# A change to a kernel

A Trainium2 kernel in raw Bass. Each change is traced through the code before it is run; then its result is given, and at the end why.

## The inputs

From the reference program:

~~~python
kernel_name = 'mk_lm_tower_d1_tok_ids1024_r4_67f6c7'
~~~

The reference program's inputs, by name, type and shape:

~~~text
x: int32 [64, 128]
L0_tok_domain_map: int32 [50257]
L0_tok_emb_table: float32 [50257, 256]
L0_tok_W_exp: float32 [8, 32, 256]
L0_tok_W_proj: float32 [8, 256, 32]
L0_attn_beta: float32 [16]
L0_attn_Wq: float32 [256, 256]
L0_attn_bq: float32 [256]
L0_attn_Wk: float32 [256, 256]
L0_attn_bk: float32 [256]
L0_attn_Wv: float32 [256, 256]
L0_attn_bv: float32 [256]
L0_attn_Wo: float32 [256, 256]
L0_attn_bo: float32 [256]
L0_ffn_Wg: float32 [256, 8]
L0_ffn_bg: float32 [8]
L0_ffn_We: float32 [256, 256]
L0_ffn_be: float32 [256]
~~~

## The kernel

This version passes the check below.

~~~python
import concourse.bass as bass
from concourse import mybir
from contextlib import ExitStack
FP32 = mybir.dt.float32
BF16 = mybir.dt.bfloat16
FP32R = mybir.dt.float32r
INT32 = mybir.dt.int32
ALU = mybir.AluOpType
ACT = mybir.ActivationFunctionType
AX = mybir.AxisListType
SEQ, BATCH = 64, 128
DIM = 256
VOCAB = 50257
N_DOM, EXPAND = 8, 32
HEADS, D_HEAD = 16, 16
DILATION = 4
N_EXP = 8
LN_EPS = 1e-5
TOKENS = SEQ * BATCH
TILE = 128
CHUNK = 2 * TILE
N_CHUNK = TOKENS // CHUNK
BLOCK = 32
BLOCKS = TILE // BLOCK
HALVES = DIM // 128
QUAD_HEADS = HEADS // 4
C_IDENT, C_MASK, C_SLOT, C_DOMAIN, C_END = 0, 128, 160, 164, 166
class Chunk:
    def __init__(self, offset, j=None):
        self.par = offset % 2
        self.quad = offset % 4
        self.k = offset if j is None else 4 * j + offset
        self.pair = offset // 2 if j is None else 2 * j + offset // 2
IDS_LAG, LAST_LAG = -2, 5
LOOP_FROM, LOOP_TO = 10, 30
def run_steps(engine, step):
    def peeled(n):
        step(lambda lag: Chunk(n - lag) if 0 <= n - lag < N_CHUNK else None)
    for n in range(LOOP_FROM):
        peeled(n)
    with engine.Fori(0, (LOOP_TO - LOOP_FROM) // 4) as j:
        for s in range(4):
            step(lambda lag: Chunk(LOOP_FROM + s - lag, j))
    for n in range(LOOP_TO, N_CHUNK + LAST_LAG):
        peeled(n)
def is_first(c):
    return isinstance(c.k, int) and c.k == 0
def wait_past(engine, sem, count):
    if not isinstance(count, int) or count > 0:
        engine.wait_ge(sem, count)
def at_most_all(count, per_chunk=1):
    return min(count, per_chunk * N_CHUNK) if isinstance(count, int) else count
def build_lm_tower(nc, ids, domain_map, emb_table, w_exp, w_proj, wq, wk, wv, wo, bo, wg, bg, we, be,
                   columns, consts, out):
    ctx = ExitStack()
    with ctx:
        def sb(name, shape, dt=FP32):
            return ctx.enter_context(nc.sbuf_tensor(name, shape, dt))
        def sem(name):
            return ctx.enter_context(nc.semaphore(name))
        const_sb = sb("const_sb", [128, C_END])
        ident = const_sb[:, C_IDENT:C_IDENT + 128]
        causal = const_sb[:, C_MASK:C_MASK + BLOCK]
        slot_mask = const_sb[:, C_SLOT:C_SLOT + 4]
        row_domain = const_sb[:, C_DOMAIN:C_DOMAIN + 2]
        ident_bf = sb("ident_bf", [128, 128], BF16)
        ones_bf = sb("ones_bf", [128, 128], BF16)
        w_exp_sb = sb("w_exp_sb", [128, HALVES, DIM])
        w_proj_sb = sb("w_proj_sb", [128, HALVES, DIM])
        wq_sb = sb("wq_sb", [128, HALVES, DIM])
        wk_sb = sb("wk_sb", [128, HALVES, DIM])
        wv_sb = sb("wv_sb", [128, HALVES, DIM])
        wo_sb = sb("wo_sb", [128, HALVES, DIM])
        wf_sb = sb("wf_sb", [128, HALVES, DIM + N_EXP])
        columns_sb = sb("columns_sb", [128, 4, HALVES])
        bq_sb, bk_sb, bv_sb, beta_sb = (columns_sb[:, n, :] for n in range(4))
        q_scale = sb("q_scale", [128, HALVES])
        q_bias = sb("q_bias", [128, HALVES])
        N_BIAS = 2 * DIM + N_EXP
        parts_of = {name: [sb(f"{name}_{part}", [128, HALVES, width], FP32R) for part in ("hi", "lo")]
                    for name, width in (("w_exp", DIM), ("w_proj", DIM), ("wq", DIM), ("wk", DIM), ("wv", DIM), ("wo", DIM), ("wf", DIM + N_EXP))}
        bias_row = sb("bias_row", [1, N_BIAS])
        bias_rest = sb("bias_rest", [1, N_BIAS])
        bias_rest2 = sb("bias_rest2", [1, N_BIAS])
        bo_sb = sb("bo_sb", [128, DIM])
        bias_parts = sb("bias_parts", [128, N_BIAS], BF16)
        minus_half = sb("minus_half", [128, 2])
        minus_one = sb("minus_one", [128, 2])
        eps = sb("eps", [128, 2])
        def pair(name, shape, dt=FP32):
            return [sb(f"{name}{p}", shape, dt) for p in range(2)]
        id_sb = pair("id_sb", [128, 2], INT32)
        dom_int = pair("dom_int", [128, 2], INT32)
        dom_bf = pair("dom_bf", [128, 2], BF16)
        def four(name, shape, dt=FP32):
            return [sb(f"{name}{p}", shape, dt) for p in range(4)]
        base = pair("base", [128, 2, DIM])
        base_hi = pair("base_hi", [128, HALVES, CHUNK], FP32R)
        base_lo = pair("base_lo", [128, HALVES, CHUNK], FP32R)
        dom_row = pair("dom_row", [128, CHUNK])
        expert_t = pair("expert_t", [128, HALVES, CHUNK])
        expert_hi = pair("expert_hi", [128, HALVES, CHUNK], FP32R)
        expert_lo = pair("expert_lo", [128, HALVES, CHUNK], FP32R)
        h1 = four("h1", [128, 2, DIM])
        h1_bo = four("h1_bo", [128, 2, DIM])
        xn1 = pair("xn1", [128, 2, DIM])
        xn1_hi = pair("xn1_hi", [128, HALVES, CHUNK], FP32R)
        xn1_lo = pair("xn1_lo", [128, HALVES, CHUNK], FP32R)
        q_t = pair("q_t", [128, HALVES, CHUNK])
        k_t = pair("k_t", [128, HALVES, CHUNK])
        k_slots = pair("k_slots", [128, HALVES, 4, CHUNK])
        v_diag = pair("v_diag", [128, 2, BLOCKS, 4, D_HEAD + 1, 4])
        scores = pair("scores", [128, 16, BLOCK])
        shifted = pair("shifted", [128, 16, BLOCK])
        probs = pair("probs", [128, 16, BLOCK])
        probs_t = [[sb(f"probs_t{p}{t}", [128, 16, BLOCK]) for t in range(2)] for p in range(2)]
        score_max = pair("score_max", [128, 16])
        prob_inv = pair("prob_inv", [128, 2, HEADS])
        context = pair("context", [128, 2, HEADS, D_HEAD])
        ctx_hi = pair("ctx_hi", [128, HALVES, CHUNK], FP32R)
        ctx_lo = pair("ctx_lo", [128, HALVES, CHUNK], FP32R)
        h2 = four("h2", [128, 2, DIM])
        xn2 = pair("xn2", [128, 2, DIM])
        xn2_hi = pair("xn2_hi", [128, HALVES, CHUNK], FP32R)
        xn2_lo = pair("xn2_lo", [128, HALVES, CHUNK], FP32R)
        out_sb = pair("out_sb", [128, 2, DIM])
        gate_max = pair("gate_max", [128, 2])
        gate_shift = pair("gate_shift", [128, 2, N_EXP])
        gate_exp = pair("gate_exp", [128, 2, N_EXP])
        gate_sum = pair("gate_sum", [128, 2])
        gate_best = pair("gate_best", [128, 2])
        ln = []
        for w in (1, 2):
            ln.append(dict(
                raw=pair(f"ln{w}_raw", [128, 2, 6]), stat=pair(f"ln{w}_stat", [128, 2, 2]),
                var=pair(f"ln{w}_var", [128, 2]), rstd=pair(f"ln{w}_rstd", [128, 2]),
                mr=pair(f"ln{w}_mr", [128, 2]), shift=pair(f"ln{w}_shift", [128, 2])))
        ps = ctx.enter_context(nc.psum_tensor("ps", [128, 8, 512], FP32))
        def halves(bank):
            return ps[:, bank, :].rearrange("p (a n) -> p a n", a=2)
        ps_ctx = ps[:, 0:2, 0:HEADS * (D_HEAD + 1)].rearrange("p t (m e) -> p t m e", m=HEADS)
        ps_bo = ps[:, 0, 0:DIM]
        ps_ctx_t, ps_xn2_t = halves(0), halves(1)
        ps_base_t, ps_attn = halves(2), halves(2)
        ps_k = halves(3)
        ps_scores = [ps[:, bank, :].rearrange("p (m t) -> p m t", t=BLOCK) for bank in (3, 2)]
        ps_ffn = ps[:, 4:6, 0:DIM + N_EXP]
        ps_dom, ps_expert = ps[:, 4, 0:CHUNK], halves(5)
        ps_v = halves(6)
        ps_wo_bv = ps[0:1, 6, 0:DIM]
        ps_q, ps_xn1_t, ps_tok = halves(7), halves(7), halves(7)
        s_consts, s_wexp, s_wproj, s_qkvw, s_wof, s_rows, s_columns = (
            sem(n) for n in ("consts_in", "wexp_in", "wproj_in", "qkv_weights_in", "wo_wffn_in", "bias_rows_in",
                             "columns_in"))
        s_passed = sem("passed")
        s_setup_v, s_setup_g, s_setup_a, s_setup_p = (sem(n) for n in ("setup_vector", "setup_pool", "setup_act",
                                                                       "setup_pe"))
        v_diag_cleared, weights_hi, weights_lo = (sem(n) for n in ("v_diag_cleared", "weights_hi", "weights_lo"))
        ids_in, base_in, dom_in, out_stored = ([sem(f"{n}{p}") for p in range(2)]
                                               for n in ("ids_in", "base_in", "dom_in", "out_stored"))
        dom_cast = sem("dom_cast")
        base_turned, dom_spread, expert_done, tok_done, xn1_turned = (
            sem(n) for n in ("base_turned", "dom_spread", "expert_done", "tok_done", "xn1_turned"))
        q_done, k_done, v_done, ctx_done, ctx_turned, attn_done, xn2_turned, ffn_done = (
            sem(n) for n in ("q_done", "k_done", "v_done", "ctx_done", "ctx_turned", "attn_done", "xn2_turned",
                             "ffn_done"))
        scores_done, scores_masked, max_done, scores_shifted, exp_done, probs_turned = (
                [sem(f"{n}{t}") for t in range(2)]
                for n in ("scores_done", "scores_masked", "max_done", "scores_shifted", "exp_done",
                          "probs_turned"))
        base_hi_saved, dom_saved, expert_hi_saved, xn1_saved, xn1_hi_saved, k_saved, q_saved, v_saved, ctx_hi_saved, xn2_saved, \
            xn2_hi_saved, gate_exp_done = (
                sem(n) for n in ("base_hi_saved", "dom_saved", "expert_hi_saved", "xn1_saved", "xn1_hi_saved", "k_saved", "q_saved",
                                 "v_saved", "ctx_hi_saved", "xn2_saved", "xn2_hi_saved", "gate_exp_done"))
        base_lo_saved, expert_masked, h1_saved, xn1_lo_saved, k_spread, inv_done, ctx_saved, ctx_lo_saved, h2_saved, xn2_lo_saved, gate_max_done, \
            gate_shifted, gate_sum_done, gate_ready, out_saved = (
                sem(n) for n in ("base_lo_saved", "expert_masked", "h1_saved", "xn1_lo_saved", "k_spread", "inv_done", "ctx_saved", "ctx_lo_saved",
                                 "h2_saved", "xn2_lo_saved", "gate_max_done", "gate_shifted", "gate_sum_done",
                                 "gate_ready", "out_saved"))
        ln_raw = [sem(f"ln{w}_raw_done") for w in (1, 2)]
        ln_stat = [sem(f"ln{w}_stat_done") for w in (1, 2)]
        expert_lo_saved, h1_bo_saved = sem("expert_lo_saved"), sem("h1_bo_saved")
        ln_var = [sem(f"ln{w}_var_done") for w in (1, 2)]
        ln_rstd = [sem(f"ln{w}_rstd_done") for w in (1, 2)]
        ln_mr = [sem(f"ln{w}_mr_done") for w in (1, 2)]
        ln_shift = [sem(f"ln{w}_shift_done") for w in (1, 2)]
        def stand_alone(engine, c):
            if not isinstance(c.k, int):
                engine.sem_inc(s_passed, 1)
        ids_by_chunk = ids.rearrange("(c p) t -> c p t", p=128)
        out_by_chunk = out.rearrange("(c t p) f -> c p t f", t=2, p=128)
        block = ctx.enter_context(nc.Block())
        @block.sync
        def _(sp):
            def load_ids(c):
                wait_past(sp, base_in[c.par], 32 * c.pair)
                wait_past(sp, dom_in[c.par], 32 * c.pair)
                stand_alone(sp, c)
                sp.dma_start(id_sb[c.par][:, :], ids_by_chunk[c.k]).then_inc(ids_in[c.par], 16)
            load_ids(Chunk(0))
            load_ids(Chunk(1))
            sp.dma_start(const_sb[:, :], consts).then_inc(s_consts, 16)
            sp.dma_start(columns_sb[:, :, :], columns).then_inc(s_columns, 16)
            sp.dma_start(w_exp_sb[:, :, :], w_exp.rearrange("(a p) m -> p a m", p=128)).then_inc(s_wexp, 16)
            sp.dma_start(w_proj_sb[:, :, :], w_proj.rearrange("(a p) m -> p a m", p=128)).then_inc(s_wproj, 16)
            sp.wait_ge(base_in[0], 32)
            for w, dst in ((wq, wq_sb), (wk, wk_sb), (wv, wv_sb)):
                sp.dma_start(dst[:, :, :], w.rearrange("(a p) m -> p a m", p=128)).then_inc(s_qkvw, 16)
            sp.dma_start(wo_sb[:, :, :], wo.rearrange("(a p) m -> p a m", p=128)).then_inc(s_wof, 16)
            sp.dma_start(wf_sb[:, :, 0:DIM], we.rearrange("(a p) m -> p a m", p=128)).then_inc(s_wof, 16)
            sp.dma_start(wf_sb[:, :, DIM:], wg.rearrange("(a p) m -> p a m", p=128)).then_inc(s_wof, 16)
            for b, at, n in ((bo, 0, DIM), (be, DIM, DIM), (bg, 2 * DIM, N_EXP)):
                sp.dma_start(bias_row[0:1, at:at + n], b.rearrange("(a n) -> a n", a=1)).then_inc(s_rows, 16)
            def step(chunk_of):
                if (c := chunk_of(IDS_LAG)) is not None:
                    load_ids(c)
                if (c := chunk_of(LAST_LAG)) is not None:
                    sp.wait_ge(out_saved, 2 * c.k + 2)
                    stand_alone(sp, c)
                    sp.dma_start(out_by_chunk[c.k], out_sb[c.par][:, :, :]).then_inc(out_stored[c.par], 16)
            run_steps(sp, step)
            for p in range(2):
                sp.wait_ge(out_stored[p], 16 * (N_CHUNK // 2))
        @block.gpsimd
        def _(pool):
            def gather(c):
                pool.wait_ge(ids_in[c.par], 16 * c.pair + 16)
                wait_past(pool, h1_saved, c.k - 1)
                wait_past(pool, dom_cast, c.k - 1)
                stand_alone(pool, c)
                for t in range(2):
                    pool.indirect_dma_start(base[c.par][:, t, :], None, emb_table,
                                            bass.IndirectOffsetOnAxis(id_sb[c.par][:, t:t + 1], 0))\
                        .then_inc(base_in[c.par], 16)
                for t in range(2):
                    pool.indirect_dma_start(dom_int[c.par][:, t:t + 1], None, domain_map,
                                            bass.IndirectOffsetOnAxis(id_sb[c.par][:, t:t + 1], 0))\
                        .then_inc(dom_in[c.par], 16)
            def cast_domains(c):
                pool.wait_ge(dom_in[c.par], 32 * c.pair + 32)
                wait_past(pool, dom_spread, c.k - 1)
                stand_alone(pool, c)
                pool.tensor_copy(dom_bf[c.par][:, :], dom_int[c.par][:, :]).then_inc(dom_cast, 1)
            def layernorm_scalars(w, c):
                L, p = ln[w], c.par
                pool.wait_ge(ln_stat[w], c.k + 1)
                wait_past(pool, xn1_saved if w == 0 else xn2_saved, c.k - 1)
                pool.tensor_tensor(L["var"][p][:, :], L["stat"][p][:, :, 1], eps[:, :], ALU.add)\
                    .then_inc(ln_var[w], 1)
                pool.wait_ge(ln_var[w], c.k + 1)
                pool.tensor_tensor(L["rstd"][p][:, :], L["var"][p][:, :], minus_half[:, :], ALU.pow)\
                    .then_inc(ln_rstd[w], 1)
                pool.wait_ge(ln_rstd[w], c.k + 1)
                pool.tensor_tensor(L["mr"][p][:, :], L["stat"][p][:, :, 0], L["rstd"][p][:, :], ALU.mult)\
                    .then_inc(ln_mr[w], 1)
                pool.wait_ge(ln_mr[w], c.k + 1)
                pool.tensor_tensor(L["shift"][p][:, :], L["mr"][p][:, :], minus_one[:, :], ALU.mult)\
                    .then_inc(ln_shift[w], 1)
            def save_expert_lo(c):
                pool.wait_ge(expert_hi_saved, c.k + 1)
                wait_past(pool, tok_done, c.k - 1)
                pool.tensor_tensor(expert_lo[c.par][:, :, :], expert_t[c.par][:, :, :],
                                   expert_hi[c.par][:, :, :].bitcast(FP32), ALU.subtract)\
                    .then_inc(expert_lo_saved, 1)
            def add_output_bias(c):
                pool.wait_ge(h1_saved, c.k + 1)
                if is_first(c):
                    pool.wait_ge(s_setup_a, 2)
                wait_past(pool, h2_saved, c.k - 3)
                pool.tensor_tensor(h1_bo[c.quad][:, :, :], h1[c.quad][:, :, :],
                                   bo_sb[:, :].unsqueeze(1).to_broadcast([128, 2, DIM]), ALU.add)\
                    .then_inc(h1_bo_saved, 1)
            def shift_scores(c, t):
                pool.wait_ge(max_done[t], c.k + 1)
                wait_past(pool, exp_done[t], c.k)
                pool.tensor_tensor(shifted[t][:, :, :], scores[t][:, :, :],
                                   score_max[t][:, :].unsqueeze(2).to_broadcast([128, 16, BLOCK]),
                                   ALU.subtract).then_inc(scores_shifted[t], 1)
            for tile, value in ((minus_half, -0.5), (minus_one, -1.0), (eps, LN_EPS)):
                pool.memset(tile[:, :], value).then_inc(s_setup_g, 1)
            pool.wait_ge(s_setup_g, 3)
            def step(chunk_of):
                if (c := chunk_of(4)) is not None:
                    shift_scores(c, 0)
                if (c := chunk_of(1)) is not None:
                    cast_domains(c)
                if (c := chunk_of(4)) is not None:
                    add_output_bias(c)
                    shift_scores(c, 1)
                if (c := chunk_of(2)) is not None:
                    layernorm_scalars(0, c)
                if (c := chunk_of(0)) is not None:
                    gather(c)
                if (c := chunk_of(1)) is not None:
                    save_expert_lo(c)
                if (c := chunk_of(5)) is not None:
                    layernorm_scalars(1, c)
            run_steps(pool, step)
        @block.scalar
        def _(act):
            act.wait_ge(s_columns, 16)
            act.activation(q_scale[:, :], beta_sb[:, :], ACT.Exp, scale=-1.0).then_inc(s_setup_a, 1)
            def round_weights(names, sbs, arrived, count):
                act.wait_ge(arrived, count)
                for name, w_sb in zip(names, sbs):
                    act.activation(parts_of[name][0][:, :, :], w_sb[:, :, :], ACT.Copy).then_inc(weights_hi, 1)
            round_weights(("w_exp",), (w_exp_sb,), s_wexp, 16)
            round_weights(("w_proj",), (w_proj_sb,), s_wproj, 16)
            def save_domains(c):
                act.wait_ge(dom_spread, c.k + 1)
                wait_past(act, expert_masked, c.k - 1)
                act.activation(dom_row[c.par][:, :], ps_dom, ACT.Copy).then_inc(dom_saved, 1)
            def normalise(w, c, src, dst, saved, turned):
                L, p = ln[w], c.par
                act.wait_ge(ln_shift[w], c.k + 1)
                wait_past(act, turned, c.k - 1)
                for t in range(2):
                    last = act.activation(dst[p][:, t, :], src[:, t, :], ACT.Identity,
                                          scale=L["rstd"][p][:, t:t + 1], bias=L["shift"][p][:, t:t + 1])
                last.then_inc(saved, 1)
            def save_hi(c, psum, hi, produced, saved, used):
                act.wait_ge(produced, c.k + 1)
                wait_past(act, used, c.k - 1)
                act.activation(hi[c.par][:, :, :], psum, ACT.Copy).then_inc(saved, 1)
            def save_expert_hi(c):
                act.wait_ge(expert_masked, c.k + 1)
                wait_past(act, tok_done, c.k - 1)
                act.activation(expert_hi[c.par][:, :, :], expert_t[c.par][:, :, :], ACT.Copy)\
                   .then_inc(expert_hi_saved, 1)
            def save_output_bias():
                act.wait_ge(s_setup_p, 2)
                act.activation(bo_sb[:, :], ps_bo, ACT.Copy).then_inc(s_setup_a, 1)
            def gate_exponentials(c):
                act.wait_ge(gate_shifted, c.k + 1)
                wait_past(act, gate_sum_done, c.k - 1)
                act.activation(gate_exp[c.par][:, :, :], gate_shift[c.par][:, :, :], ACT.Exp)\
                   .then_inc(gate_exp_done, 1)
            def save_k(c):
                act.wait_ge(k_done, c.k + 1)
                wait_past(act, k_spread, c.k - 1)
                for a in range(HALVES):
                    last = act.activation(k_t[c.par][:, a, :], ps_k[:, a, :], ACT.Identity,
                                          bias=bk_sb[:, a:a + 1])
                last.then_inc(k_saved, 1)
            def save_q(c):
                act.wait_ge(q_done, c.k + 1)
                if is_first(c):
                    act.wait_ge(s_setup_v, 3)
                for t in range(2):
                    wait_past(act, scores_done[t], c.k - 1)
                for a in range(HALVES):
                    last = act.activation(q_t[c.par][:, a, :], ps_q[:, a, :], ACT.Identity,
                                          scale=q_scale[:, a:a + 1], bias=q_bias[:, a:a + 1])
                last.then_inc(q_saved, 1)
            def save_v_diagonal(c):
                act.wait_ge(v_done, c.k + 1)
                wait_past(act, ctx_done, c.k - 1)
                if isinstance(c.k, int) and c.k < 2:
                    act.wait_ge(v_diag_cleared, 2 * c.k + 2)
                for b in range(BLOCKS):
                    for u in range(4):
                        last = act.activation(v_diag[c.par][32 * u:32 * u + 32, :, b, u, 0:D_HEAD, :],
                                              ps_v[32 * b:32 * b + 32, :, 64 * u:64 * u + 64]
                                              .rearrange("p t (d i) -> p t d i", i=4), ACT.Copy)
                last.then_inc(v_saved, 1)
            def exponentials(c, t):
                act.wait_ge(scores_shifted[t], c.k + 1)
                wait_past(act, probs_turned[t], c.k)
                act.activation(probs[t][:, :, :], shifted[t][:, :, :], ACT.Exp).then_inc(exp_done[t], 1)
            def step(chunk_of):
                if (c := chunk_of(5)) is not None:
                    normalise(1, c, h2[c.quad], xn2, xn2_saved, xn2_turned)
                if (c := chunk_of(2)) is not None:
                    save_k(c)
                if (c := chunk_of(0)) is not None:
                    save_hi(c, ps_base_t, base_hi, base_turned, base_hi_saved, expert_done)
                if (c := chunk_of(4)) is not None:
                    save_hi(c, ps_ctx_t, ctx_hi, ctx_turned, ctx_hi_saved, attn_done)
                if (c := chunk_of(0)) is not None:
                    save_domains(c)
                    if is_first(c):
                        round_weights(("wq", "wk", "wv"), (wq_sb, wk_sb, wv_sb), s_qkvw, 16 * 3)
                if (c := chunk_of(5)) is not None:
                    save_hi(c, ps_xn2_t, xn2_hi, xn2_turned, xn2_hi_saved, ffn_done)
                if (c := chunk_of(3)) is not None:
                    exponentials(c, 0)
                    exponentials(c, 1)
                if (c := chunk_of(2)) is not None:
                    save_q(c)
                if (c := chunk_of(1)) is not None:
                    normalise(0, c, h1[c.quad], xn1, xn1_saved, xn1_turned)
                if (c := chunk_of(0)) is not None:
                    save_expert_hi(c)
                if (c := chunk_of(1)) is not None:
                    save_hi(c, ps_xn1_t, xn1_hi, xn1_turned, xn1_hi_saved, v_done)
                if (c := chunk_of(2)) is not None:
                    save_v_diagonal(c)
                if (c := chunk_of(5)) is not None:
                    gate_exponentials(c)
                if (c := chunk_of(1)) is not None:
                    if is_first(c):
                        round_weights(("wo", "wf"), (wo_sb, wf_sb), s_wof, 16 * 3)
                if (c := chunk_of(2)) is not None:
                    if is_first(c):
                        save_output_bias()
            run_steps(act, step)
        @block.vector
        def _(dve):
            dve.wait_ge(s_consts, 16)
            dve.tensor_copy(ident_bf[:, :], ident)
            dve.memset(ones_bf[:, :], 1.0)
            dve.memset(bias_parts[:, :], 0.0).then_inc(s_setup_v, 1)
            dve.wait_ge(s_setup_a, 1)
            dve.tensor_scalar(q_scale[:, :], q_scale[:, :], float(D_HEAD) ** -0.5, None, ALU.mult)\
               .then_inc(s_setup_v, 1)
            dve.wait_ge(s_setup_v, 2)
            dve.tensor_tensor(q_bias[:, :], bq_sb[:, :], q_scale[:, :], ALU.mult).then_inc(s_setup_v, 1)
            def split_biases():
                dve.wait_ge(s_setup_p, 1)
                dve.wait_ge(s_rows, 16 * 3)
                dve.tensor_tensor(bias_row[0:1, 0:DIM], ps_wo_bv, bias_row[0:1, 0:DIM], ALU.add)\
                   .then_inc(s_setup_v, 1)
                dve.wait_ge(s_setup_v, 4)
                dve.tensor_copy(bias_parts[0:1, :], bias_row[0:1, :]).then_inc(s_setup_v, 1)
                dve.wait_ge(s_setup_v, 5)
                dve.tensor_tensor(bias_rest[0:1, :], bias_row[0:1, :], bias_parts[0:1, :], ALU.subtract)\
                   .then_inc(s_setup_v, 1)
                dve.wait_ge(s_setup_v, 6)
                dve.tensor_copy(bias_parts[32:33, :], bias_rest[0:1, :])
                dve.tensor_copy(bias_row[0:1, :].bitcast(BF16)[:, 0:N_BIAS], bias_rest[0:1, :])\
                   .then_inc(s_setup_v, 1)
                dve.wait_ge(s_setup_v, 7)
                dve.tensor_tensor(bias_rest2[0:1, :], bias_rest[0:1, :],
                                  bias_row[0:1, :].bitcast(BF16)[:, 0:N_BIAS], ALU.subtract)\
                   .then_inc(s_setup_v, 1)
                dve.wait_ge(s_setup_v, 8)
                dve.tensor_copy(bias_parts[64:65, :], bias_rest2[0:1, :]).then_inc(s_setup_v, 1)
            def split_weights(names, sbs, done_before):
                for n, (name, w_sb) in enumerate(zip(names, sbs)):
                    hi, lo = parts_of[name]
                    dve.wait_ge(weights_hi, done_before + n + 1)
                    dve.tensor_tensor(lo[:, :, :], w_sb[:, :, :], hi[:, :, :].bitcast(FP32), ALU.subtract)\
                       .then_inc(weights_lo, 1)
            def clear_v_diagonal(p):
                dve.memset(v_diag[p][:, :, :, :, :, :], 0.0).then_inc(v_diag_cleared, 1)
                dve.wait_ge(v_diag_cleared, 2 * p + 1)
                for u in range(4):
                    last = dve.memset(v_diag[p][32 * u:32 * u + 32, :, :, u, D_HEAD, :], 1.0)
                last.then_inc(v_diag_cleared, 1)
            clear_v_diagonal(0)
            split_weights(("w_exp",), (w_exp_sb,), 0)
            def save_lo(c, psum, hi, lo, hi_saved, saved, used):
                dve.wait_ge(hi_saved, c.k + 1)
                wait_past(dve, used, c.k - 1)
                dve.tensor_tensor(lo[c.par][:, :, :], psum, hi[c.par][:, :, :].bitcast(FP32), ALU.subtract)\
                   .then_inc(saved, 1)
            def statistics(w, c, src):
                L, p = ln[w], c.par
                dve.wait_ge(h1_saved if w == 0 else h2_saved, c.k + 1)
                wait_past(dve, ln_shift[w], c.k - 1)
                for t in range(2):
                    last = dve.bn_stats(L["raw"][p][:, t, :], src[:, t, :])
                last.then_inc(ln_raw[w], 1)
                dve.wait_ge(ln_raw[w], c.k + 1)
                stand_alone(dve, c)
                for t in range(2):
                    last = dve.bn_aggr(L["stat"][p][:, t, :], L["raw"][p][:, t, :])
                last.then_inc(ln_stat[w], 1)
            def mask_experts(c):
                dve.wait_ge(expert_done, c.k + 1)
                dve.wait_ge(dom_saved, c.k + 1)
                wait_past(dve, expert_lo_saved, c.k - 1)
                for a in range(HALVES):
                    last = dve.scalar_tensor_tensor(expert_t[c.par][:, a, :], dom_row[c.par][:, :],
                                                    row_domain[:, a:a + 1], ps_expert[:, a, :],
                                                    ALU.is_equal, ALU.mult)
                last.then_inc(expert_masked, 1)
            def first_residual(c):
                dve.wait_ge(tok_done, c.k + 1)
                dve.wait_ge(base_in[c.par], 32 * c.pair + 32)
                wait_past(dve, xn1_saved, c.k - 3)
                wait_past(dve, h1_bo_saved, c.k - 3)
                dve.scalar_tensor_tensor(h1[c.quad][:, :, :], ps_tok, 0.1, base[c.par][:, :, :],
                                         ALU.mult, ALU.add).then_inc(h1_saved, 1)
            def second_residual(c):
                dve.wait_ge(attn_done, c.k + 1)
                dve.wait_ge(h1_bo_saved, c.k + 1)
                wait_past(dve, xn2_saved, c.k - 3)
                wait_past(dve, out_saved, 2 * c.k - 6)
                dve.tensor_tensor(h2[c.quad][:, :, :], ps_attn, h1_bo[c.quad][:, :, :], ALU.add)\
                   .then_inc(h2_saved, 1)
            def spread_k(c):
                dve.wait_ge(k_saved, c.k + 1)
                for t in range(2):
                    wait_past(dve, scores_done[t], c.k - 1)
                for i in range(4):
                    last = dve.tensor_scalar(k_slots[c.par][:, :, i, :], k_t[c.par][:, :, :],
                                             slot_mask[:, i:i + 1], None, ALU.mult)
                last.then_inc(k_spread, 1)
            def mask_scores(c, t):
                dve.wait_ge(scores_done[t], c.k + 1)
                wait_past(dve, scores_shifted[t], c.k)
                dve.tensor_tensor(scores[t][:, :, :], ps_scores[t],
                                  causal.unsqueeze(1).to_broadcast([128, 16, BLOCK]), ALU.add)\
                   .then_inc(scores_masked[t], 1)
            def take_max(c, t):
                dve.wait_ge(scores_masked[t], c.k + 1)
                dve.tensor_reduce(score_max[t][:, :], scores[t][:, :, :], AX.X, ALU.max)\
                   .then_inc(max_done[t], 1)
            def turn_probs(c, t):
                dve.wait_ge(exp_done[t], c.k + 1)
                wait_past(dve, ctx_done, c.k - 1)
                dve.transpose(probs_t[c.par][t][:, :, :], probs[t][:, :, :]).then_inc(probs_turned[t], 1)
            def divide_context(c):
                dve.wait_ge(ctx_done, c.k + 1)
                wait_past(dve, ctx_turned, c.k - 1)
                dve.reciprocal(prob_inv[c.par][:, :, :], ps_ctx[:, :, :, D_HEAD]).then_inc(inv_done, 1)
                dve.wait_ge(inv_done, c.k + 1)
                dve.tensor_tensor(context[c.par][:, :, :, :], ps_ctx[:, :, :, 0:D_HEAD],
                                  prob_inv[c.par][:, :, :].unsqueeze(3).to_broadcast([128, 2, HEADS, D_HEAD]),
                                  ALU.mult).then_inc(ctx_saved, 1)
            def shift_gate(c):
                dve.wait_ge(ffn_done, c.k + 1)
                wait_past(dve, gate_exp_done, c.k - 1)
                dve.tensor_reduce(gate_max[c.par][:, :], ps_ffn[:, :, DIM:], AX.X, ALU.max)\
                   .then_inc(gate_max_done, 1)
                dve.wait_ge(gate_max_done, c.k + 1)
                dve.tensor_tensor(gate_shift[c.par][:, :, :], ps_ffn[:, :, DIM:],
                                  gate_max[c.par][:, :].unsqueeze(2).to_broadcast([128, 2, N_EXP]),
                                  ALU.subtract).then_inc(gate_shifted, 1)
            def best_probability(c):
                dve.wait_ge(gate_exp_done, c.k + 1)
                wait_past(dve, out_saved, 2 * c.k - 2)
                dve.tensor_reduce(gate_sum[c.par][:, :], gate_exp[c.par][:, :, :], AX.X, ALU.add)\
                   .then_inc(gate_sum_done, 1)
                dve.wait_ge(gate_sum_done, c.k + 1)
                dve.reciprocal(gate_best[c.par][:, :], gate_sum[c.par][:, :]).then_inc(gate_ready, 1)
            def final_residual(c):
                dve.wait_ge(gate_ready, c.k + 1)
                wait_past(dve, out_stored[c.par], 16 * c.pair)
                for t in range(2):
                    dve.scalar_tensor_tensor(out_sb[c.par][:, t, :], ps_ffn[:, t, 0:DIM],
                                             gate_best[c.par][:, t:t + 1], h2[c.quad][:, t, :],
                                             ALU.mult, ALU.add).then_inc(out_saved, 1)
            def step(chunk_of):
                if (c := chunk_of(0)) is not None:
                    save_lo(c, ps_base_t, base_hi, base_lo, base_hi_saved, base_lo_saved, expert_done)
                if (c := chunk_of(4)) is not None:
                    save_lo(c, ps_ctx_t, ctx_hi, ctx_lo, ctx_hi_saved, ctx_lo_saved, attn_done)
                if (c := chunk_of(2)) is not None:
                    spread_k(c)
                if (c := chunk_of(3)) is not None:
                    turn_probs(c, 0)
                if (c := chunk_of(5)) is not None:
                    save_lo(c, ps_xn2_t, xn2_hi, xn2_lo, xn2_hi_saved, xn2_lo_saved, ffn_done)
                if (c := chunk_of(3)) is not None:
                    turn_probs(c, 1)
                if (c := chunk_of(0)) is not None:
                    if is_first(c):
                        split_weights(("w_proj",), (w_proj_sb,), 1)
                    mask_experts(c)
                    if is_first(c):
                        split_weights(("wq", "wk", "wv"), (wq_sb, wk_sb, wv_sb), 2)
                if (c := chunk_of(4)) is not None:
                    second_residual(c)
                if (c := chunk_of(2)) is not None:
                    mask_scores(c, 0)
                if (c := chunk_of(1)) is not None:
                    save_lo(c, ps_xn1_t, xn1_hi, xn1_lo, xn1_hi_saved, xn1_lo_saved, v_done)
                if (c := chunk_of(4)) is not None:
                    statistics(1, c, h2[c.quad])
                if (c := chunk_of(5)) is not None:
                    shift_gate(c)
                if (c := chunk_of(2)) is not None:
                    take_max(c, 0)
                if (c := chunk_of(5)) is not None:
                    best_probability(c)
                if (c := chunk_of(3)) is not None:
                    divide_context(c)
                if (c := chunk_of(2)) is not None:
                    mask_scores(c, 1)
                    take_max(c, 1)
                if (c := chunk_of(5)) is not None:
                    final_residual(c)
                if (c := chunk_of(0)) is not None:
                    first_residual(c)
                    statistics(0, c, h1[c.quad])
                    if is_first(c):
                        clear_v_diagonal(1)
                if (c := chunk_of(1)) is not None:
                    if is_first(c):
                        split_weights(("wo", "wf"), (wo_sb, wf_sb), 5)
                        split_biases()
            run_steps(dve, step)
        @block.tensor
        def _(pe):
            def turn(src, dst, sem_done):
                for a in range(HALVES):
                    for t in range(2):
                        last = pe.transpose(dst[:, a, t * TILE:(t + 1) * TILE],
                                            src[:, t, a * 128:(a + 1) * 128], ident)
                last.then_inc(sem_done, 1)
            def features_out(dst, weight, src_hi, src_lo, sem_done):
                w_hi, w_lo = weight
                passes = ((w_hi, src_hi), (w_hi, src_lo), (w_lo, src_hi))
                for m in range(HALVES):
                    for a in range(HALVES):
                        for n, (w, src) in enumerate(passes):
                            last = pe.matmul(dst[:, m, :], w[:, a, m * 128:(m + 1) * 128], src[:, a, :],
                                             start=(a == 0 and n == 0), stop=(a == HALVES - 1 and n == 2))
                last.then_inc(sem_done, 1)
            def tokens_out(dst, weight, src_hi, src_lo, sem_done, bias=None):
                w_hi, w_lo = weight
                passes = ((src_hi, w_hi), (src_hi, w_lo), (src_lo, w_hi))
                for t in range(2):
                    for a in range(HALVES):
                        for n, (src, w) in enumerate(passes):
                            last = pe.matmul(dst[:, t, :], src[:, a, t * TILE:(t + 1) * TILE], w[:, a, :],
                                             start=(a == 0 and n == 0),
                                             stop=(a == HALVES - 1 and n == 2 and bias is None))
                    if bias is not None:
                        last = pe.matmul(dst[:, t, :], ones_bf[:, :], bias, start=False, stop=True)
                last.then_inc(sem_done, 1)
            def turn_base(c):
                if is_first(c):
                    pe.wait_ge(s_consts, 16)
                pe.wait_ge(base_in[c.par], 32 * c.pair + 32)
                wait_past(pe, base_lo_saved, c.k)
                wait_past(pe, scores_masked[1], c.k - 2)
                wait_past(pe, h2_saved, c.k - 4)
                turn(base[c.par], ps_base_t, base_turned)
            def spread_domains(c):
                if is_first(c):
                    pe.wait_ge(s_setup_v, 1)
                pe.wait_ge(dom_cast, c.k + 1)
                wait_past(pe, dom_saved, c.k)
                wait_past(pe, out_saved, 2 * c.k - 10)
                for t in range(2):
                    last = pe.matmul(ps_dom[:, t * TILE:(t + 1) * TILE],
                                     dom_bf[c.par][:, t:t + 1].to_broadcast([128, 128]), ident_bf[:, :],
                                     start=True, stop=True)
                last.then_inc(dom_spread, 1)
            def expert_product(c):
                if is_first(c):
                    pe.wait_ge(weights_lo, 1)
                pe.wait_ge(base_lo_saved, c.k + 1)
                wait_past(pe, expert_masked, c.k)
                wait_past(pe, out_saved, 2 * c.k - 10)
                features_out(ps_expert, parts_of["w_exp"], base_hi[c.par], base_lo[c.par], expert_done)
            def token_projection(c):
                if is_first(c):
                    pe.wait_ge(weights_lo, 2)
                pe.wait_ge(expert_lo_saved, c.k + 1)
                wait_past(pe, h1_saved, c.k)
                wait_past(pe, q_saved, c.k - 1)
                wait_past(pe, xn1_lo_saved, c.k)
                tokens_out(ps_tok, parts_of["w_proj"], expert_hi[c.par], expert_lo[c.par], tok_done)
            def turn_xn1(c):
                pe.wait_ge(xn1_saved, c.k + 1)
                wait_past(pe, xn1_lo_saved, c.k)
                wait_past(pe, q_saved, c.k)
                pe.wait_ge(h1_saved, c.k + 1)
                turn(xn1[c.par], ps_xn1_t, xn1_turned)
            def k_product(c):
                if is_first(c):
                    pe.wait_ge(weights_lo, 5)
                pe.wait_ge(xn1_lo_saved, c.k + 1)
                wait_past(pe, k_saved, c.k)
                wait_past(pe, scores_masked[0], c.k)
                features_out(ps_k, parts_of["wk"], xn1_hi[c.par], xn1_lo[c.par], k_done)
            def q_product(c):
                pe.wait_ge(xn1_lo_saved, c.k + 1)
                wait_past(pe, q_saved, c.k)
                pe.wait_ge(h1_saved, at_most_all(c.k + 2))
                features_out(ps_q, parts_of["wq"], xn1_hi[c.par], xn1_lo[c.par], q_done)
            def v_product(c):
                if is_first(c):
                    pe.wait_ge(s_setup_v, 4)
                pe.wait_ge(xn1_lo_saved, c.k + 1)
                wait_past(pe, v_saved, c.k)
                tokens_out(ps_v, parts_of["wv"], xn1_hi[c.par], xn1_lo[c.par], v_done)
            def score_product(c, t):
                pe.wait_ge(q_saved, c.k + 1)
                pe.wait_ge(k_spread, c.k + 1)
                wait_past(pe, scores_masked[t], c.k)
                if t == 0:
                    pe.wait_ge(k_saved, c.k + 1)
                else:
                    pe.wait_ge(base_lo_saved, at_most_all(c.k + 3))
                    wait_past(pe, h2_saved, c.k - 1)
                stand_alone(pe, c)
                for b in range(BLOCKS):
                    cols = slice(t * TILE + b * BLOCK, t * TILE + (b + 1) * BLOCK)
                    for u in range(4):
                        rows = slice(64 * (u % 2), 64 * (u % 2) + 64)
                        last = pe.matmul(ps_scores[t][32 * u:32 * u + 32, 4 * b:4 * b + 4, :],
                                         q_t[c.par][rows, u // 2, cols],
                                         k_slots[c.par][rows, u // 2, :, cols], start=True, stop=True)
                last.then_inc(scores_done[t], 1)
            def context_product(c):
                if is_first(c):
                    pe.wait_ge(s_setup_a, 2)
                pe.wait_ge(v_saved, c.k + 1)
                for t in range(2):
                    pe.wait_ge(probs_turned[t], c.k + 1)
                wait_past(pe, ctx_saved, c.k)
                wait_past(pe, ctx_lo_saved, c.k)
                wait_past(pe, xn2_lo_saved, c.k - 1)
                for t in range(2):
                    for i in range(4):
                        for b in range(BLOCKS):
                            last = pe.matmul(ps_ctx[32 * b:32 * b + 32, t, 4 * i:4 * i + 4, :],
                                             probs_t[c.par][t][:, 4 * b + i, :],
                                             v_diag[c.par][:, t, b, :, :, i], start=True, stop=True)
                last.then_inc(ctx_done, 1)
            def turn_context(c):
                pe.wait_ge(ctx_saved, c.k + 1)
                wait_past(pe, ctx_lo_saved, c.k)
                turn(context[c.par][:, :, :, :].rearrange("p t m d -> p t (m d)"), ps_ctx_t, ctx_turned)
            def output_product(c):
                if is_first(c):
                    pe.wait_ge(weights_lo, 6)
                pe.wait_ge(ctx_lo_saved, c.k + 1)
                wait_past(pe, h2_saved, c.k)
                pe.wait_ge(scores_masked[1], at_most_all(c.k + 2))
                pe.wait_ge(base_lo_saved, at_most_all(c.k + 5))
                tokens_out(ps_attn, parts_of["wo"], ctx_hi[c.par], ctx_lo[c.par], attn_done)
            def turn_xn2(c):
                pe.wait_ge(xn2_saved, c.k + 1)
                wait_past(pe, xn2_lo_saved, c.k)
                pe.wait_ge(ctx_saved, at_most_all(c.k + 2))
                turn(xn2[c.par], ps_xn2_t, xn2_turned)
            def feed_forward(c):
                if is_first(c):
                    pe.wait_ge(weights_lo, 7)
                pe.wait_ge(xn2_lo_saved, c.k + 1)
                wait_past(pe, out_saved, 2 * c.k)
                pe.wait_ge(dom_saved, at_most_all(c.k + 6))
                pe.wait_ge(expert_masked, at_most_all(c.k + 6))
                tokens_out(ps_ffn, parts_of["wf"], xn2_hi[c.par], xn2_lo[c.par], ffn_done,
                           bias_parts[:, DIM:])
            def add_up_v_bias():
                pe.wait_ge(s_columns, 16)
                pe.wait_ge(s_wof, 16 * 3)
                for a in range(HALVES):
                    last = pe.matmul(ps_wo_bv, bv_sb[:, a:a + 1], wo_sb[:, a, :],
                                     start=(a == 0), stop=(a == HALVES - 1))
                last.then_inc(s_setup_p, 1)
            def spread_output_bias():
                pe.wait_ge(s_setup_v, 9)
                pe.matmul(ps_bo, ones_bf[:, :], bias_parts[:, 0:DIM], start=True, stop=True)\
                  .then_inc(s_setup_p, 1)
            def step(chunk_of):
                if (c := chunk_of(2)) is not None:
                    k_product(c)
                if (c := chunk_of(1)) is not None:
                    token_projection(c)
                if (c := chunk_of(4)) is not None:
                    turn_context(c)
                if (c := chunk_of(5)) is not None:
                    turn_xn2(c)
                if (c := chunk_of(0)) is not None:
                    turn_base(c)
                if (c := chunk_of(2)) is not None:
                    v_product(c)
                if (c := chunk_of(0)) is not None:
                    spread_domains(c)
                if (c := chunk_of(2)) is not None:
                    q_product(c)
                if (c := chunk_of(4)) is not None:
                    output_product(c)
                if (c := chunk_of(0)) is not None:
                    expert_product(c)
                if (c := chunk_of(2)) is not None:
                    score_product(c, 0)
                if (c := chunk_of(1)) is not None:
                    turn_xn1(c)
                if (c := chunk_of(5)) is not None:
                    feed_forward(c)
                if (c := chunk_of(3)) is not None:
                    context_product(c)
                if (c := chunk_of(2)) is not None:
                    score_product(c, 1)
                if (c := chunk_of(1)) is not None:
                    if is_first(c):
                        add_up_v_bias()
                if (c := chunk_of(2)) is not None:
                    if is_first(c):
                        spread_output_bias()
            run_steps(pe, step)
def lay_out_constants():
    import numpy as np
    c = np.zeros((128, C_END), np.float32)
    p = np.arange(128)
    c[:, C_IDENT:C_IDENT + 128] = np.eye(128)
    query, key = (p % BLOCK)[:, None], np.arange(BLOCK)[None, :]
    seen = (query // 16 == key // 16) & (key <= query)
    c[:, C_MASK:C_MASK + BLOCK] = np.where(seen, 0.0, -1e30)
    c[:, C_SLOT:C_SLOT + 4] = (p // D_HEAD % 4)[:, None] == np.arange(4)[None, :]
    c[:, C_DOMAIN:C_DOMAIN + 2] = (p[:, None] + 128 * np.arange(2)[None, :]) // EXPAND
    return c
def kernel(**inputs):
    import numpy as np
    import concourse.bacc as bacc
    from concourse.bass_utils import run_bass_kernel_spmd
    a = {k: np.asarray(v) for k, v in inputs.items()}
    order = a["x"].reshape(SEQ // DILATION, DILATION, BATCH).transpose(2, 1, 0).reshape(N_CHUNK, 2, 128)
    in_ctx_order = a["L0_attn_Wo"].T.reshape(4, 4, D_HEAD, DIM).transpose(1, 0, 2, 3).reshape(DIM, DIM)
    bv_in_ctx_order = a["L0_attn_bv"].reshape(4, 4, D_HEAD).transpose(1, 0, 2).reshape(DIM)
    wv_in_quad_order = a["L0_attn_Wv"].T.reshape(DIM, 4, 4, D_HEAD).transpose(0, 1, 3, 2).reshape(DIM, DIM)
    per_feature = [a["L0_attn_bq"], a["L0_attn_bk"], bv_in_ctx_order, np.repeat(a["L0_attn_beta"], D_HEAD)]
    arrays = {
        "ids": order.transpose(0, 2, 1).reshape(N_CHUNK * 128, 2),
        "domain_map": a["L0_tok_domain_map"].reshape(VOCAB, 1),
        "emb_table": a["L0_tok_emb_table"],
        "w_exp": a["L0_tok_W_exp"].reshape(DIM, DIM).T,
        "w_proj": a["L0_tok_W_proj"].transpose(0, 2, 1).reshape(DIM, DIM),
        "wq": a["L0_attn_Wq"].T, "wk": a["L0_attn_Wk"].T, "wv": wv_in_quad_order, "wo": in_ctx_order,
        "columns": np.stack([x.reshape(HALVES, 128).T for x in per_feature], 1),
        "bo": a["L0_attn_bo"],
        "wg": a["L0_ffn_Wg"], "bg": a["L0_ffn_bg"], "we": a["L0_ffn_We"], "be": a["L0_ffn_be"],
        "consts": lay_out_constants(),
    }
    arrays = {k: np.ascontiguousarray(v) for k, v in arrays.items()}
    nc = bacc.Bacc("TRN2", target_bir_lowering=False, num_devices=1)
    args = {k: nc.dram_tensor(k, v.shape, mybir.dt.from_np(v.dtype), kind="ExternalInput").ap()
            for k, v in arrays.items()}
    out = nc.dram_tensor("out", (TOKENS, DIM), FP32, kind="ExternalOutput").ap()
    build_lm_tower(nc, out=out, **args)
    r = run_bass_kernel_spmd(nc, [arrays], core_ids=[0])
    got = np.asarray(r.results[0]["out"])
    return got.reshape(BATCH, DILATION, SEQ // DILATION, DIM).transpose(2, 1, 0, 3).reshape(SEQ, BATCH, DIM)
~~~

## The check

Each version is built for the chip and then run in the instruction-level simulator with its race detector on. The run must end, and the outputs must be finite and agree with the reference within bounds. A version can fail by a data race, a semaphore race, a deadlock, NaN or inf, wrong values, a read of memory that it has not written, or a refusal by the build. The simulator fills memory that was never written with NaN and refuses most reads of bytes that still belong to an earlier tile.

## Change 1, to the kernel above

~~~diff
--- before.py
+++ after.py
@@ -139,7 +139,7 @@
         def halves(bank):
             return ps[:, bank, :].rearrange("p (a n) -> p a n", a=2)
         ps_ctx = ps[:, 0:2, 0:HEADS * (D_HEAD + 1)].rearrange("p t (m e) -> p t m e", m=HEADS)
-        ps_bo = ps[:, 0, 0:DIM]
+        ps_bo, ps_wo_bv = ps[:, 0, 0:DIM], ps[0:1, 1, 0:DIM]
         ps_ctx_t, ps_xn2_t = halves(0), halves(1)
         ps_base_t, ps_attn = halves(2), halves(2)
         ps_k = halves(3)
@@ -147,7 +147,6 @@
         ps_ffn = ps[:, 4:6, 0:DIM + N_EXP]
         ps_dom, ps_expert = ps[:, 4, 0:CHUNK], halves(5)
         ps_v = halves(6)
-        ps_wo_bv = ps[0:1, 6, 0:DIM]
         ps_q, ps_xn1_t, ps_tok = halves(7), halves(7), halves(7)
         s_consts, s_wexp, s_wproj, s_qkvw, s_wof, s_rows, s_columns = (
             sem(n) for n in ("consts_in", "wexp_in", "wproj_in", "qkv_weights_in", "wo_wffn_in", "bias_rows_in",
@@ -383,6 +382,8 @@
                 if (c := chunk_of(5)) is not None:
                     save_hi(c, ps_xn2_t, xn2_hi, xn2_turned, xn2_hi_saved, ffn_done)
                 if (c := chunk_of(3)) is not None:
+                    if is_first(c):
+                        save_output_bias()
                     exponentials(c, 0)
                     exponentials(c, 1)
                 if (c := chunk_of(2)) is not None:
@@ -400,9 +401,6 @@
                 if (c := chunk_of(1)) is not None:
                     if is_first(c):
                         round_weights(("wo", "wf"), (wo_sb, wf_sb), s_wof, 16 * 3)
-                if (c := chunk_of(2)) is not None:
-                    if is_first(c):
-                        save_output_bias()
             run_steps(act, step)
         @block.vector
         def _(dve):
@@ -585,9 +583,10 @@
                 if (c := chunk_of(0)) is not None:
                     first_residual(c)
                     statistics(0, c, h1[c.quad])
+                if (c := chunk_of(1)) is not None:
                     if is_first(c):
                         clear_v_diagonal(1)
-                if (c := chunk_of(1)) is not None:
+                if (c := chunk_of(2)) is not None:
                     if is_first(c):
                         split_weights(("wo", "wf"), (wo_sb, wf_sb), 5)
                         split_biases()
@@ -674,8 +673,6 @@
                 pe.wait_ge(h1_saved, at_most_all(c.k + 2))
                 features_out(ps_q, parts_of["wq"], xn1_hi[c.par], xn1_lo[c.par], q_done)
             def v_product(c):
-                if is_first(c):
-                    pe.wait_ge(s_setup_v, 4)
                 pe.wait_ge(xn1_lo_saved, c.k + 1)
                 wait_past(pe, v_saved, c.k)
                 tokens_out(ps_v, parts_of["wv"], xn1_hi[c.par], xn1_lo[c.par], v_done)
@@ -765,6 +762,9 @@
                     v_product(c)
                 if (c := chunk_of(0)) is not None:
                     spread_domains(c)
+                if (c := chunk_of(3)) is not None:
+                    if is_first(c):
+                        spread_output_bias()
                 if (c := chunk_of(2)) is not None:
                     q_product(c)
                 if (c := chunk_of(4)) is not None:
@@ -784,9 +784,6 @@
                 if (c := chunk_of(1)) is not None:
                     if is_first(c):
                         add_up_v_bias()
-                if (c := chunk_of(2)) is not None:
-                    if is_first(c):
-                        spread_output_bias()
             run_steps(pe, step)
 def lay_out_constants():
     import numpy as np
~~~

### Trace

1. Hunks in order.
 - `ps_wo_bv` moves from bank 6 to `ps[0:1, 1, 0:DIM]`. `ps_bo` stays in bank 0.
 - ACT: `save_output_bias()` moves from the end of step n=2 to n=3, ahead of `exponentials(0, 0)`.
 - DVE: `clear_v_diagonal(1)` moves from n=0 to n=1. `split_weights(("wo","wf"),…,5)` and `split_biases()` move from n=1 to n=2.
 - PE: `v_product` loses `pe.wait_ge(s_setup_v, 4)`. `spread_output_bias()` moves from the end of n=2 to n=3, after `spread_domains(3)`. `add_up_v_bias()` stays at the end of n=1.

2. Is bank 1 free for `ps_wo_bv`? Bank 1 holds `ps_ctx` (t=1) and `ps_xn2_t`. Their first writers are `context_product(0)` at n=3 and `turn_xn2(0)` at n=5. `add_up_v_bias` writes at n=1. The only reader is the first add of `split_biases`, after `dve.wait_ge(s_setup_p, 1)`; it increments `s_setup_v` to 4. `spread_output_bias` waits for `s_setup_v` 9 on PE before `context_product(0)` is issued, so the read has finished before bank 1 is overwritten.

3. Does removing the `s_setup_v` 4 wait expose anything? It protected bank 6, where `v_product(0)` writes `ps_v`. Bank 6 now has no other user. The weights for `v_product` are covered by `pe.wait_ge(weights_lo, 5)` in `k_product(0)`, earlier in n=2. `ones_bf` and `ident_bf` are covered by `s_setup_v` 1 in `spread_domains(0)`. `feed_forward(0)` at n=5 reads `bias_parts`, behind the 9 awaited at n=3.

4. Bank 0: `spread_output_bias` writes `ps_bo` at n=3 and ACT reads it after `s_setup_p` 2. `context_product(0)`, later in PE n=3, has `pe.wait_ge(s_setup_a, 2)`, met by the bias copy's own increment. ACT's read is therefore complete first. While DVE reads bank 1, PE is not in bank 1: its work then touches banks 2 to 7, and bank 0 comes only after 9.

5. Can PE at n=3 stall on `s_setup_v` 9 for ever? DVE must end n=2. Late there is `first_residual(2)`, needing `tok_done` 3, that is `token_projection(2)`, which PE issues at n=3 as second item, before the spread. It needs `expert_lo_saved` 3 from Pool n=3, `q_saved` 1 from ACT n=2, `h1_saved` 2 and `xn1_lo_saved` 2. `expert_hi_saved` 3 comes from ACT n=2 after `expert_masked` 3, which precedes `first_residual(2)` on DVE. `statistics(0, 2)` then needs `ln_shift` 1, from Pool n=2.

6. The other items ahead of the spread: `k_product(1)` needs `scores_masked[0]` 1; `turn_base(3)` needs `scores_masked[1]` 1 and `base_lo_saved` 3, all before `first_residual(2)` in DVE n=2. `v_product(1)` needs `v_saved` 1 from ACT n=2. `spread_domains(3)` needs `dom_cast` 4, which Pool makes at n=4. Before it stands only `shift_scores(0, 0)`, needing `max_done[0]` 1 from DVE n=2. No cycle so far.

7. Does Pool n=4 block? `add_output_bias(0)` waits for `s_setup_a` 2, from ACT n=3. It stands after `cast_domains(3)`, so PE can reach the spread. `exponentials(0, 1)` needs `shift_scores(0, 1)`, which Pool issues behind that bias add. Since `save_output_bias()` precedes both exponentials on ACT, the circle does not form. ACT items before it, `save_k(1)`, base `save_hi(3)` and `save_domains(3)`, need only PE work issued before the spread.

8. `split_weights` at n=2 needs `weights_hi` 6 and 7, from ACT at the end of n=1. The users wait for `weights_lo` 6 at n=4 and 7 at n=5. The order of DVE increments, 1 to 7, is unchanged.

9. `clear_v_diagonal(1)` at n=1 brings `v_diag_cleared` to 3 and 4. `save_v_diagonal(0)` needs 2, from setup. `save_v_diagonal(1)` at ACT n=3 waits for 4. Its `v_saved` then carries the order to `context_product(1)`. The two clears remain in one engine's order, so each threshold has one meaning.

10. Operands: the one-row output keeps partition 0 and 256 fp32 columns, 1024 bytes in one bank. Per the Trainium skill's PSUM page, `first_mm` clears bits only in its own bank and quadrants; later context groups each use `start=True`. All moved calls fall in peeled steps, n below 10, with integer `c.k`.

11. The riskiest access is `ps_wo_bv` in bank 1, closed by `pe.wait_ge(s_setup_v, 9)` before `context_product(0)`. The riskiest wait is `s_setup_a` 2 on Pool, closed by the place of `save_output_bias()` ahead of the exponentials. No fault was found, so a pass is expected.

Verdict before the run: it passes the check (chance of passing: 92 in 100).

### Result

The version passed the check.

## Why change 1 passed

A near version deadlocked:

~~~text
DeadlockException: Deadlock detected!
simulate(): machine quiescent with 12 timeline(s) still parked — deadlock:
  Core 0: ACT waits for PL, PL waits for ACT.
  The program has branches, so an instruction said to be still to come may never run.
  Core 0: ACT is stuck at I-1142 (Activation, kernel.py:368): scores_shifted1 (Sem144) is 0 and must be >= 1. PL I-336 (TensorTensor, kernel.py:275) would add 1, but comes 1 instruction after I-334, where PL is stuck; 15 more instructions would add to it.
[cut]
~~~

From that version to this one:

~~~diff
--- before.py
+++ after.py
@@ -383,11 +383,10 @@
                     save_hi(c, ps_xn2_t, xn2_hi, xn2_turned, xn2_hi_saved, ffn_done)
                 if (c := chunk_of(3)) is not None:
+                    if is_first(c):
+                        save_output_bias()
                     exponentials(c, 0)
                     exponentials(c, 1)
                 if (c := chunk_of(2)) is not None:
                     save_q(c)
-                if (c := chunk_of(3)) is not None:
-                    if is_first(c):
-                        save_output_bias()
                 if (c := chunk_of(1)) is not None:
                     normalise(0, c, h1[c.quad], xn1, xn1_saved, xn1_turned)
@@ -764,4 +763,7 @@
                 if (c := chunk_of(0)) is not None:
                     spread_domains(c)
+                if (c := chunk_of(3)) is not None:
+                    if is_first(c):
+                        spread_output_bias()
                 if (c := chunk_of(2)) is not None:
                     q_product(c)
@@ -772,7 +774,4 @@
                 if (c := chunk_of(2)) is not None:
                     score_product(c, 0)
-                if (c := chunk_of(3)) is not None:
-                    if is_first(c):
-                        spread_output_bias()
                 if (c := chunk_of(1)) is not None:
                     turn_xn1(c)
~~~

The riskiest place is the ring of waits around the output bias. On Pool at n=4, `add_output_bias(0)` waits for `s_setup_a` 2 and stands ahead of `shift_scores(0, 1)`. ACT alone raises `s_setup_a` to 2, in `save_output_bias()`. ACT's `exponentials(0, 1)` waits for `scores_shifted[1]` 1, which that Pool call makes.

Here `save_output_bias()` stands before both exponentials, so the ring is open. In the near version it stands after `exponentials(0, 1)` and `save_q`. The message fits: ACT stuck on `scores_shifted1`, 0 and to be 1, and Pool I-336 behind I-334. That I-334 is the bias add waiting for `s_setup_a` is likely, since the message does not print its wait.

The ACT move alone would not do (not run). It waits for `s_setup_p` 2, and the near version's `spread_output_bias()` follows `score_product(1, 0)`, which waits for `q_saved` 2 from `save_q(1)`, later on ACT. This version puts the spread before `q_product(1)`, so that second ring is open too.

Bank 1 is safe since `spread_output_bias` waits for `s_setup_v` 9 before `context_product(0)`. The rule, that a queue waits in program order, comes from the code and the message.

On a chip. No chip run of this version is shown, and a pass in the simulator leaves that open.

The trace in hindsight. The forecast was right. Step 7 decided it: it names `s_setup_a` 2, the Pool order and the place ahead of the exponentials, which is the ring the near version closed. Steps 5 and 6 rightly show that PE reaches the spread, with `tok_done` 3 and `dom_cast` 4 recounted. Step 7 leaves out that `save_domains(3)` also waits for `expert_masked` 2, which DVE makes at n=1. The run settles the doubts about a stall on `s_setup_v` 9 and about the reuse of bank 1, in the simulator only.

To carry over. When a one-time setup copy moves later on an in-order queue, list every wait on its semaphore, see what stands behind that wait on the other engine, and check that the copy's own queue does not need it first; do the same for the copy's producer.
